# A change to a kernel

A Trainium2 kernel in raw Bass. Each change is traced through the code before it is run; then its result is given, and at the end why.

## The inputs

From the reference program:

~~~python
kernel_name = 'mk_xattn_ffn_d2_seqx_r8_7a8386'
~~~

The reference program's inputs, by name, type and shape:

~~~text
x: float32 [8, 128, 128]
ctx_768: float32 [8, 128, 96]
L0_xattn_Wq: float32 [128, 512]
L0_xattn_Wk: float32 [96, 512]
L0_xattn_Wv: float32 [96, 512]
L0_xattn_Wo: float32 [512, 128]
L0_xattn_bo: float32 [128]
L0_ffn_Wg: float32 [128, 8]
L0_ffn_W1: float32 [8, 128, 256]
L0_ffn_W2: float32 [8, 128, 256]
L0_ffn_W3: float32 [8, 256, 128]
L1_xattn_Wq: float32 [128, 128]
L1_xattn_bq: float32 [128]
L1_xattn_Wk: float32 [96, 128]
L1_xattn_bk: float32 [128]
L1_xattn_Wv: float32 [96, 128]
L1_xattn_bv: float32 [128]
L1_xattn_Wo: float32 [128, 128]
L1_xattn_bo: float32 [128]
L1_ffn_k0: bool [256, 512]
L1_ffn_k1: bool [512, 512]
L1_ffn_k2: bool [512, 128]
L1_ffn_s0: float32 []
L1_ffn_s1: float32 []
L1_ffn_s2: float32 []
~~~

## The kernel

This version passes the check below. Parts that the changes do not touch are left out, as marked.

~~~python
from contextlib import ExitStack
import concourse.bass as bass
from concourse import mybir
F32 = mybir.dt.float32
F32R = mybir.dt.float32r
I32 = mybir.dt.int32
U32 = mybir.dt.uint32
U8 = mybir.dt.uint8
ALU = mybir.AluOpType
ACT = mybir.ActivationFunctionType
X = mybir.AxisListType.X
P = 128
NB = 8
NP = NB // 2
TG = 512
NT = NB * P // TG
C = 128
# ... lines 18 to 22 left out
E = 8
# ... lines 24 to 26 left out
NG = 4
# ... lines 28 to 33 left out
def program(nc, a, out):
    with ExitStack() as ctx:
        def sb(name, shape, dt=F32):
            return ctx.enter_context(nc.sbuf_tensor(name, shape, dt))
        def sem(name):
            return ctx.enter_context(nc.semaphore(name))
        x_sb = sb("x_sb", [P, NB, C])
# ... lines 41 to 44 left out
        warm = sb("warm", [P, 1])
        ctxT = sb("ctxT", [CK1, NB * P])
        ctxT_hi = sb("ctxT_hi", [CK1, NB * P], F32R)
        ctxT_lo = sb("ctxT_lo", [CK1, NB * P], F32R)
        stats = sb("stats", [P, NB, 6])
        meanvar = sb("meanvar", [P, NB, 2])
        ve = sb("ve", [P, NB])
# ... lines 52 to 57 stand in the diff
        w_raw = sb("w_raw", [P, 2, I0])
        wq0, wk0, w12 = w_raw[:, 0, :], w_raw[0:CK, 1, :], w_raw
        wq0_hi = sb("wq0_hi", [C, I0], F32R)
        wq0_lo = sb("wq0_lo", [C, I0], F32R)
        wk0_hi = sb("wk0_hi", [CK1, I0], F32R)
        wk0_lo = sb("wk0_lo", [CK1, I0], F32R)
        wv0 = sb("wv0", [CK, I0])
# ... lines 65 to 77 left out
        wg = sb("wg", [C, E])
        wg_hi = sb("wg_hi", [C, E], F32R)
        wg_lo = sb("wg_lo", [C, E], F32R)
        lg = sb("lg", [P, NB, E])
# ... lines 82 to 84 left out
        iota_e = sb("iota_e", [P, NB, E])
# ... lines 86 to 89 left out
        pick = sb("pick", [P, 2, NB, E])
        picked = sb("picked", [P, 2, NB, E])
        comb = sb("comb", [P, E, NB])
# ... lines 93 to 106 left out
        ones_r = sb("ones_r", [2, TG], F32R)
# ... lines 108 to 112 left out
        part = sb("part", [P, 2, TG], F32R)
        k_st = sb("k_st", [P, NG, NB * P], F32R)
        k_bd = sb("k_bd", [P, 2, NG, 4, P], F32R)
        q_st = sb("q_st", [P, 2, NG, P], F32R)
# ... lines 117 to 128 left out
        scale = sb("scale", [P, 3])
        scale2 = sb("scale2", [P, 3])
        h_c = sb("h_c", [P, 2, F1 // P, TG], F32R)
# ... lines 132 to 134 left out
        lgT = kT0[0:E, 3, :]
# ... lines 136 to 138 left out
        q_all = h_c[:, :, :, :].rearrange("p s k n -> p (s k n)").rearrange("p (g n) -> p g n", g=NG)
# ... lines 140 to 148 left out
        ps = ctx.enter_context(nc.psum_tensor("ps", [P, 8, 512], F32))
        M0 = 6
        NK1 = 2 * NP
        LN_BANK = ((M0, 5), (4, M0 + 1), (3, M0 + 1), (0, M0 + 1))
        ld_x, ld_ctx, ld_v0, ld_w0, ld_w1, ld_d = (sem(n) for n in ("ld_x", "ld_ctx", "ld_v0", "ld_w0", "ld_w1", "ld_d"))
        ld_up = [sem("ld_up0"), sem("ld_up1")]
        ld_down = [sem("ld_down0"), sem("ld_down1")]
        stored = sem("stored")
        const_ok, zeros_ok, split_w0, split_w1, masks = (sem(n) for n in (
            "const_ok", "zeros_ok", "split_w0", "split_w1", "masks"))
# ... lines 159 to 166 stand in the diff
                                    "oT_ps", "oT", "wo", "x"))
        g_T, g_lT, g_ps, g_lg, g_top, g_idx, g_f, g_d, g_e, g_s, g_w, g_pick, g_sel, g_ok = (
            sem("g_" + n) for n in ("T", "lT", "ps", "lg", "top", "idx", "f", "d", "e", "s", "w", "pick", "sel", "ok"))
        b_hi, b_lo, b_h, b_g, b_silu, b_u, b_y, b_acc = (
            sem("b_" + n) for n in ("hi", "lo", "h", "g", "silu", "u", "y", "acc"))
        k1_ps, k1_part, k1_st, v1_ps, v1_ok = (sem(n) for n in ("k1_ps", "k1_part", "k1_st", "v1_ps", "v1_ok"))
        c_q_ps, c_part, c_q, c_k, c_qs, c_v, c_s, c_max, c_sub, c_exp, c_pt_ps, c_pt, c_o, c_ov, c_ovT, c_rs, c_norm, \
            c_oT_ps, c_oT, c_wo, c_x = (
                sem("c_" + n) for n in ("q_ps", "part", "q", "k", "qs", "v", "s", "max", "sub", "exp", "pt_ps", "pt", "o",
                                        "ov", "ovT", "rs", "norm", "oT_ps", "oT", "wo", "x"))
        d_w, d_ps, d_relu_a, d_relu_v, d_yT, d_hi, d_lo, d_lo_p, d_y, d_yT_ps, d_x = (
            sem("d_" + n) for n in ("w", "ps", "relu_a", "relu_v", "yT", "hi", "lo", "lo_p", "y", "yT_ps", "x"))
# ... lines 179 to 185 left out
        def diagonal(j, half, column):
            flat = v_bd[j].rearrange("p h c -> p (h c)")
            first = half * 8 * P + column
            return bass.AP(tensor=flat.tensor, offset=flat.offset + first, ap=[flat.ap[0], [P + 8, 8], [1, 8]])
        block = ctx.enter_context(nc.Block())
        @block.sync
        def _(sp):
            sp.dma_start(ctx_sb[:, :, :], A["ctx_768"].rearrange("b t c -> t b c")).then_inc(ld_ctx, 16)
            sp.dma_start(wv0[:, :], A["L0_xattn_Wv"]).then_inc(ld_v0, 16)
            sp.dma_start(x_sb[:, :, :], A["x"].rearrange("b t c -> t b c")).then_inc(ld_x, 16)
# ... lines 196 to 204 left out
            for dst, src in ((k0_i[:, :, :], A["L1_ffn_k0"].rearrange("(k p) c -> p k c", p=P)),
                             (k1_i[:, :, :], A["L1_ffn_k1"].rearrange("(k p) c -> p k c", p=P)),
                             (k2_i[:, :, :], A["L1_ffn_k2"].rearrange("(k p) c -> p k c", p=P)),
                             (scale[:, 0:1], row(A["L1_ffn_s0"], P)), (scale[:, 1:2], row(A["L1_ffn_s1"], P)),
                             (scale[:, 2:3], row(A["L1_ffn_s2"], P))):
# ... lines 210 to 219 left out
            with sp.Fori(1, E // 2) as i:
# ... lines 221 to 231 left out
        def _(pool):
            step = [0]
            def chain(ins):
                step[0] += 1
                ins.then_inc(pool_step, 1)
                pool.wait_ge(pool_step, step[0])
            def ln_root(s, t):
                pool.wait_ge(ln_seed, s)
                bs = slice(4 * t, 4 * t + 4)
                v, y, h, z = ve[:, bs], rs[:, bs], nt[:, bs], nu[:, bs]
                chain(pool.tensor_tensor(h, y, y, ALU.mult))
                chain(pool.tensor_tensor(h, h, v, ALU.mult))
                chain(pool.tensor_scalar(z, h, -10.0 / 3, None, ALU.add))
                chain(pool.tensor_tensor(z, z, h, ALU.mult))
                chain(pool.tensor_scalar(z, z, 5.0, None, ALU.add))
                chain(pool.tensor_tensor(y, z, y, ALU.mult))
                chain(pool.tensor_tensor(h, y, y, ALU.mult))
                chain(pool.tensor_tensor(h, h, v, ALU.mult))
                chain(pool.tensor_scalar(h, h, -0.5 * 0.375 ** 3, 1.5 * 0.375, ALU.mult, ALU.add))
                pool.tensor_tensor(y, h, y, ALU.mult).then_inc(ln_rs, 1)
            def ln_scale(s, t):
                pool.wait_ge(ln_rs, s)
                for b in range(4 * t, 4 * t + 4):
                    pool.tensor_scalar(xn[:, b, :], x_sb[:, b, :], meanvar[:, b, 0:1], rs[:, b:b + 1],
                                       ALU.subtract, ALU.mult).then_inc(ln_xn, 1)
            pool.memset(ones[:, :], 1.0).then_inc(const_ok, 1)
            chain(pool.memset(ident[:, :], 0.0))
            chain(pool.memset(zero[:, :], 0.0))
# ... lines 260 to 265 left out
            chain(pool.iota(iota_e[:, :, :], [[0, NB], [1, E]], base=0, channel_multiplier=0,
# ... lines 267 to 269 left out
            for w, hi, lo in ((wk0, wk0_hi, wk0_lo), (wq0, wq0_hi, wq0_lo)):
                rows = w.shape[0]
                chain(pool.tensor_copy(hi[0:rows, :], w))
                pool.tensor_tensor(lo[0:rows, :], w, f32(hi[0:rows, :]), ALU.subtract).then_inc(split_w0, 1)
            pool.wait_ge(ld_x, 16)
            for b in range(NB):
                pool.wait_ge(ln_xn, b + 1)
                pool.tensor_tensor(x_sb[:, b, :], x_sb[:, b, :], bo0[:, :], ALU.add).then_inc(xb0, 1)
            pool.wait_ge(ld_w1, 16 * 8)
            def split_repeated(w, hi, lo):
                chain(pool.tensor_copy(stacked(hi), repeated(w)))
                pool.tensor_tensor(stacked(lo), repeated(w), stacked(f32(hi)), ALU.subtract).then_inc(split_w1, 1)
            pool.wait_ge(k0_ps, NC0 * NT)
            split_repeated(wk1, wk1_hi, wk1_lo)
            pool.memset(f32(ones_r[:, :]), 1.0).then_inc(split_w1, 1)
            chain(pool.memset(block_of[:, :], 1.0))
            chain(pool.affine_select(out=block_of[:, :], in_=block_of[:, :], compare_op=ALU.is_ge, fill=0.0, base=0,
                                     pattern=[[-32, 4]], channel_multiplier=1))
            chain(pool.affine_select(out=block_of[:, :], in_=block_of[:, :], compare_op=ALU.is_ge, fill=0.0, base=31,
                                     pattern=[[32, 4]], channel_multiplier=-1))
            def split_expert(e, buf):
                pool.wait_ge(ld_up[buf], (e - buf) * 16 + 32)
                if not isinstance(e, int) or e >= 2:
# ... lines 293 to 300 left out
            pool.tensor_scalar(d1_w[:, :, :], k1_u[:, :, :], 2.0, -1.0, ALU.mult, ALU.add).then_inc(d_w, 1)
            pool.tensor_scalar(d2_w[:, :, :], k2_u[:, :, :], 2.0, -1.0, ALU.mult, ALU.add).then_inc(d_w, 1)
            pool.wait_ge(a_q_ps, 2 * NP)
# ... lines 304 to 312 left out
            with pool.Fori(1, E // 2) as i:
                for buf in range(2):
                    split_expert(i * 2 + buf, buf)
            def stage_k(b, j):
                keys = f32(k_st[:, :, bass.ds(b * P, P)]).unsqueeze(2).to_broadcast([P, NG, 4, P])
                blocks = block_of[:, :].unsqueeze(1).unsqueeze(3).to_broadcast([P, NG, 4, P])
                pool.tensor_tensor(k_bd[:, j, :, :, :], keys, blocks, ALU.mult).then_inc(c_k, 1)
# ... lines 320 to 324 left out
                    pool.tensor_copy(diagonal(j, half, 0), src).then_inc(c_v, 1)
            pool.wait_ge(zeros_ok, 7)
            pool.wait_ge(v1_ok, NT)
            pool.wait_ge(k1_st, 2)
            for j in range(2):
                stage_k(j, j)
                stage_v(j, j)
# ... lines 332 to 338 stand in the diff
                pool.wait_ge(c_s, p * 8 - 4)
                pool.wait_ge(k1_st, NK1)
                stage_k(p * 2, 0)
                pool.wait_ge(c_q, NG * NT)
                stage_q(p * 2, 0)
                pool.wait_ge(c_o, p * 8 - 4)
                stage_v(p * 2, 0)
# ... lines 346 to 351 left out
            ln_scale(3, 0)
# ... lines 353 to 359 left out
        def _(pe):
            def split3(dst, w_hi, w_lo, x_hi, x_lo, start=True, stop=True):
                pe.matmul(dst, w_hi, x_hi, start=start, stop=False)
                pe.matmul(dst, w_hi, x_lo, start=False, stop=False)
                return pe.matmul(dst, w_lo, x_hi, start=False, stop=stop)
            def ln_transposes(s, t):
                for k in range(4):
                    pe.wait_ge(ln_xn, NB * s + 4 * t + k + 1)
                    ins = pe.transpose(ps[:, LN_BANK[s][t], k * P:(k + 1) * P], xn[:, 4 * t + k, :], ident[:, :])
                ins.then_inc(ln_ps, 1)
# ... lines 370 to 385 left out
            def k0_keys(t, k, bank):
                sl = slice(t * TG, (t + 1) * TG)
                split3(ps[:, bank, :], wk0_hi[0:CK, k * P:(k + 1) * P], wk0_lo[0:CK, k * P:(k + 1) * P],
# ... lines 389 to 399 left out
            def a_queries(p):
                for m in range(2):
                    for k in (2 * m, 2 * m + 1):
                        ins = split3(ps[:, M0 + m, (k % 2) * 2 * P:(k % 2 + 1) * 2 * P],
# ... lines 404 to 406 left out
            def a_scores(p, j):
                for h in range(H0):
                    if isinstance(p, int) and p == 0 and j == 0 and h % 4 == 0:
# ... lines 410 to 415 left out
            def a_probs_turn(p, j):
# ... lines 417 to 419 left out
                elif isinstance(p, int) and p == 0:
# ... lines 421 to 433 left out
            def a_out_turn(p, j):
                if isinstance(p, int) and p == NP - 1:
                    pe.wait_ge(v1_ok, 1)
                pe.wait_ge(a_norm, p * 2 + j + 1)
                for k in range(NC0):
                    ins = pe.transpose(ps[:, M0 + j, k * P:(k + 1) * P], o_sb[:, j, k * P:(k + 1) * P], ident[:, :])
                ins.then_inc(a_oT_ps, 1)
            def a_out(p, j):
                pe.wait_ge(a_oT, p * 2 + j + 1)
                for k in range(NC0):
                    ins = pe.matmul(ps[:, M0 + j, 0:C], oT[:, j, k * P:(k + 1) * P], wo0[:, k, :],
                                    start=(k == 0), stop=(k == NC0 - 1))
                ins.then_inc(a_wo, 1)
            def a_step(p, first, last):
                a_probs_turn(p, 0)
                if not last:
                    if first:
# ... lines 451 to 454 left out
                else:
                    pe.wait_ge(a_x, p * 2)
                    for b in range(NB):
                        ins = pe.matmul(ps[:, M0 if b < 4 else 1, (b % 4) * C:(b % 4 + 1) * C],
# ... lines 459 to 477 left out
            pe.wait_ge(ln_lo, 1)
            pe.wait_ge(ln_hi, 1)
# ... lines 480 to 485 left out
            pe.wait_ge(ln_lo, NT)
            pe.wait_ge(ln_hi, NT)
# ... lines 488 to 490 left out
            k0_keys(1, 2, M0)
            k0_keys(1, 3, M0 + 1)
            pe.wait_ge(v0_ok, NB)
            a_step(0, True, False)
            with pe.Fori(1, NP - 1) as p:
                a_step(p, False, False)
            a_step(NP - 1, False, True)
            def k1_keys(i, m):
                for k in range(2):
                    gs, cols = slice((2 * m + k) * P, (2 * m + k + 1) * P), bass.ds(i * 2 * P, 2 * P)
                    ins = split3(ps[:, M0 + m, k * 2 * P:(k + 1) * 2 * P], wk1_hi[:, gs], wk1_lo[:, gs],
                                 ctxT_hi[:, cols], ctxT_lo[:, cols])
# ... lines 503 to 509 stand in the diff
                    v = q * NH + c
                    if not (isinstance(q, int) and q == 0):
                        pe.wait_ge(b_u, v - 1)
                    sl = slice(t * TG, (t + 1) * TG)
                    for half, bank, s in ((0, c, b_h), (HID, 2 + c, b_g)):
                        w = slice(half + c * P, half + (c + 1) * P)
                        split3(ps[:, bank, :], w12_hi[:, buf, w], w12_lo[:, buf, w],
# ... lines 517 to 521 left out
                    for c in range(NH):
                        ins = pe.matmul(ps[:, 4 + slot, k * C:(k + 1) * C], uT[:, slot, c, k * P:(k + 1) * P],
                                        w3[:, buf, c, :], start=(c == 0), stop=(c == NH - 1))
                ins.then_inc(b_y, 1)
            pe.wait_ge(ln_lo, 2 + 1)
            pe.wait_ge(b_lo, 1)
            pe.wait_ge(v1_ok, NT)
# ... lines 529 to 534 stand in the diff
            pe.wait_ge(g_lT, NT)
            for b in range(NB):
# ... lines 537 to 545 stand in the diff
                b_down(i * 4 + 1, 1, 0, i)
                b_hidden(i * 4 + 3, 1, 1)
                k1_keys(i, 1)
                b_down(i * 4 + 2, 0, 1, i)
                pe.wait_ge(b_lo, i * 2 + 3)
# ... lines 551 to 567 stand in the diff
                pe.wait_ge(ln_lo, 2 * NT + t + 1)
                pe.wait_ge(ln_hi, 2 * NT + t + 1)
                if n > NG:
                    pe.wait_ge(c_q, n)
                gs, sl = slice(g * P, (g + 1) * P), slice(t * TG, (t + 1) * TG)
                split3(ps[:, bank, :], wq1_hi[:, gs], wq1_lo[:, gs], xT_hi[:, sl], xT_lo[:, sl], stop=False)
                pe.matmul(ps[:, bank, :], bq1_s[:, gs], ones_r[:, :], start=False, stop=True).then_inc(c_q_ps, 1)
            def c_scores(p, u):
# ... lines 576 to 579 left out
                if isinstance(n, int) and n < 8:
# ... lines 581 to 587 left out
                if not (isinstance(p, int) and n < 4):
# ... lines 589 to 591 left out
            def c_turn(p, u):
                pe.wait_ge(c_exp, p * 8 + (u + 1))
                for h in range(4):
                    ins = pe.transpose(ps[:, 4 + u % 2, h * P:(h + 1) * P], sh1[:, u % 4, h * P:(h + 1) * P], ident[:, :])
                ins.then_inc(c_pt_ps, 1)
            def c_values(p, u, first):
                j, half = u // 4, u % 4 // 2
                pe.wait_ge(c_pt, p * 8 + (u + 1))
                if u % 4 == 0:
                    pe.wait_ge(c_v, p * 4 + (2 * j + 2))
                    if not (first and isinstance(p, int)):
                        pe.wait_ge(c_x, p * 2 + (j - 1))
                    elif j == 1:
                        pe.wait_ge(c_q, NG * NT)
                for h in range(4):
                    hh = 4 * (u % 4) + h
                    ins = pe.matmul(ps[:, M0 + j, half * P:(half + 1) * P], v_bd[j][:, hh, :],
                                    sh1T[:, u % 4, h * P:(h + 1) * P], start=(hh % 8 == 0), stop=(hh % 8 == 7))
                ins.then_inc(c_o, 1)
            def c_tail(b, j, stage):
                if stage == 0:
                    pe.wait_ge(c_ov, b + 1)
                    for half in range(2):
                        ins = pe.transpose(ps[:, M0 + j, (2 + half) * P:(3 + half) * P], ov[:, half * P:(half + 1) * P],
                                           ident[:, :])
                    ins.then_inc(c_ovT, 1)
                elif stage == 1:
                    pe.wait_ge(c_norm, b + 1)
                    pe.transpose(ps[:, M0 + j, 0:P], o1[:, :], ident[:, :]).then_inc(c_oT_ps, 1)
                else:
                    pe.wait_ge(c_oT, b + 1)
                    pe.matmul(ps[:, M0 + j, P:P + C], o1T[:, :], wo1[:, :], start=True, stop=True).then_inc(c_wo, 1)
            def d_unit(n):
                layer, t, m = D_ORDER[n]
                sl, ms = slice(t * TG, (t + 1) * TG), slice(m * P, (m + 1) * P)
                if n == 0:
                    pe.wait_ge(d_w, 3)
                if layer == 0:
                    pe.wait_ge(ln_lo, 3 * NT + t + 1)
                    pe.wait_ge(ln_hi, 3 * NT + t + 1)
# ... lines 632 to 636 left out
                if n >= 4:
                    pe.wait_ge(d_relu_a if n % 2 == 0 else d_relu_v, (n - 4) // 2 + 1)
                for i, (w_, x_) in enumerate(terms):
                    if layer > 0 and i % 2 == 0:
                        made = D_ORDER.index((layer - 1, t, i // 2))
                        pe.wait_ge(d_lo_p if made in (0, 2) else d_lo, made // 2 + 1 if made < 4 else made - 1)
                    ins = pe.matmul(ps[:, (n + 1) % 4, :], w_, x_, start=(i == 0), stop=(i == len(terms) - 1))
# ... lines 644 to 656 stand in the diff
                        c_tail(p * 2, 0, u - 4)
                    if last and u == 4:
                        ln_transposes(3, 0)
                    if last and u >= 6:
                        d_unit(2 * u - 12)
                        d_unit(2 * u - 11)
            pe.wait_ge(masks, 12)
            for n in range(NG):
# ... lines 665 to 672 stand in the diff
            c_step(NP - 1, False, True)
            c_tail(NB - 1, 1, 0)
            c_tail(NB - 1, 1, 1)
            c_tail(NB - 1, 1, 2)
            for n in range(4, len(D_ORDER)):
                if n == 6:
                    ln_transposes(3, 1)
# ... lines 680 to 686 left out
        def _(act):
            def table(function):
                act.activation(warm[:, :], zero[:, :], function)
            def ln_hi_copy(s, t):
                act.wait_ge(ln_ps, NT * s + t + 1)
                sl = slice(t * TG, (t + 1) * TG)
                act.activation(xT_hi[:, sl], ps[:, LN_BANK[s][t], :], ACT.Copy).then_inc(ln_hi, 1)
            for t in range(NT):
                act.wait_ge(ctxT_ps, t + 1)
                act.activation(ctxT[0:CK, t * TG:(t + 1) * TG], ps[0:CK, t, :], ACT.Copy).then_inc(ctxT_f, 1)
            act.wait_ge(const_ok, 3)
            act.wait_ge(ctxT_f, NT)
            for b in range(NB):
                act.wait_ge(v0_ps, b + 1)
                act.activation(v0[:, b, :], ps[:, 4 + b % 2, :], ACT.Copy).then_inc(v0_ok, 1)
                if b < NT:
                    sl = slice(b * TG, (b + 1) * TG)
                    act.activation(ctxT_hi[:, sl], ctxT[:, sl], ACT.Copy).then_inc(ctxT_h, 1)
            ln_hi_copy(0, 0)
            for k in (0, 2):
                act.wait_ge(k0_ps, k + 1)
                act.activation(kT0[:, k, 0:TG], ps[:, k, :], ACT.Copy).then_inc(k0_ok_a, 1)
            ln_hi_copy(0, 1)
            def a_query_copy(n):
                act.wait_ge(zeros_ok, 1)
                for m in range(2):
                    act.wait_ge(a_q_ps, n + m + 1)
                    act.activation(q_od[64:P, 2 * m:2 * m + 2, :],
                                   ps[64:P, M0 + m, :].rearrange("p (k t) -> p k t", k=2), ACT.Copy,
                                   scale=D0 ** -0.5).then_inc(a_qo, 1)
            def a_exp_heads(p, j):
                act.wait_ge(a_max, p * 2 + j + 1)
                for h in range(H0):
                    ins = act.activation(probs[:, j, h, :], ps[:, 2 * j + h // 4, (h % 4) * P:(h % 4 + 1) * P], ACT.Exp,
                                         bias=negmax[:, j, h:h + 1], scale=1.0, accum_out=sums[:, j, h:h + 1])
                ins.then_inc(a_exp, 1)
            def a_oT_copy(p, j):
                act.wait_ge(a_oT_ps, p * 2 + j + 1)
                act.activation(oT[:, j, :], ps[:, M0 + j, :], ACT.Copy).then_inc(a_oT, 1)
            def a_step(p, last):
# ... lines 727 to 730 left out
                act.activation(probsT[:, 1, 4:8, :].rearrange("p h k -> p (h k)"), ps[:, 5, :], ACT.Copy).then_inc(a_pt_a, 1)
                if last:
                    for k in range(NT):
# ... lines 734 to 736 left out
                        act.activation(v1[:, 4 * k:4 * k + 4, :], ps[:, 1 if k else M0, :].rearrange("p (b c) -> p b c", c=C),
                                       ACT.Copy).then_inc(v1_ok, 1)
                a_oT_copy(p, 0)
                a_oT_copy(p, 1)
                if last:
                    ln_hi_copy(1, 0)
# ... lines 743 to 746 left out
            with act.Fori(0, NP - 1) as p:
                a_step(p, False)
            a_step(NP - 1, True)
            table(ACT.Silu)
            def b_silu_step(q):
                for c in range(NH):
                    v = q * NH + c
                    act.wait_ge(b_h, v + 1)
                    if not (isinstance(q, int) and q == 0):
# ... lines 756 to 798 stand in the diff
                act.activation(sh1[:, u % 4, :], sh1[:, u % 4, :], ACT.Exp, scale=D1 ** -0.5).then_inc(c_exp, 1)
            def c_turn_copy(p, u):
                act.wait_ge(c_pt_ps, p * 8 + (u + 1))
                act.activation(sh1T[:, u % 4, :], ps[:, 4 + u % 2, :], ACT.Copy).then_inc(c_pt, 1)
            def c_tail(b, j, stage):
                if stage == 0:
                    act.wait_ge(c_o, b * 4 + 4)
                    act.activation(ov[:, :], ps[:, M0 + j, 0:2 * P], ACT.Copy).then_inc(c_ov, 1)
                elif stage == 2:
                    act.wait_ge(c_oT_ps, b + 1)
                    act.activation(o1T[:, :], ps[:, M0 + j, 0:P], ACT.Copy).then_inc(c_oT, 1)
            def c_step(p, first, last):
                for u in range(8):
                    if u < 3 and not first:
# ... lines 813 to 824 stand in the diff
                layer, t, m = D_ORDER[n]
                act.wait_ge(d_ps, n + 1)
                if n == 0:
                    act.wait_ge(masks, 3)
                act.activation(h_at[layer, t][:, 0, m, :], ps[:, (n + 1) % 4, :], ACT.Relu,
                               scale=scale2[:, layer:layer + 1]).then_inc(d_hi, 1)
                if n % 2 == 0:
                    if n >= 8:
                        act.wait_ge(d_lo, n - 5)
                    act.activation(relu[:, n % 4, :], ps[:, (n + 1) % 4, :], ACT.Relu,
                                   scale=scale2[:, layer:layer + 1]).then_inc(d_relu_a, 1)
            c_exp_unit(0, 0)
            c_exp_unit(0, 1)
            c_turn_copy(0, 0)
            c_step(0, True, False)
            with act.Fori(1, NP - 1) as p:
                c_step(p, False, False)
            c_step(NP - 1, False, True)
            d_evacuate(0)
            c_tail(NB - 1, 1, 0)
            d_evacuate(1)
            c_tail(NB - 1, 1, 2)
            for n in range(2, 16):
                if n == 5:
                    ln_hi_copy(3, 1)
                d_evacuate(n)
            for t in range(NT):
                act.wait_ge(d_ps, 16 + t + 1)
                act.activation(yT[:, t, :], ps[:, 1 + t, :], ACT.Copy, scale=scale[:, 2:3]).then_inc(d_yT, 1)
        @block.vector
        def _(dve):
            nwt = [0]
            def ln_stats(b):
                dve.bn_stats(stats[:, b:b + 1, :].rearrange("p o s -> p (o s)") if isinstance(b, int) else
                             stats[:, bass.ds(b, 1), :].rearrange("p o s -> p (o s)"),
                             x_sb[:, b, :] if isinstance(b, int) else
                             x_sb[:, bass.ds(b, 1), :].rearrange("p o c -> p (o c)")).then_inc(ln_st, 1)
            def newton(ins):
                nwt[0] += 1
                ins.then_inc(ln_nw, 1)
                dve.wait_ge(ln_nw, nwt[0])
            def ln_moments(s, t):
                for b in range(4 * t, 4 * t + 4):
                    dve.wait_ge(ln_st, NB * s + b + 1)
                    dve.bn_aggr(meanvar[:, b, :], stats[:, b, :]).then_inc(ln_mv, 1)
            def ln_guess(s, t):
                bs = slice(4 * t, 4 * t + 4)
                ln_moments(s, t)
                dve.wait_ge(ln_mv, NB * s + 4 * t + 4)
                newton(dve.tensor_scalar(ve[:, bs], meanvar[:, bs, 1], EPS, None, ALU.add))
                newton(dve.tensor_scalar(nt[:, bs].bitcast(I32), ve[:, bs].bitcast(I32), 1, None, ALU.logical_shift_right))
                ins = dve.tensor_scalar(rs[:, bs].bitcast(I32), nt[:, bs].bitcast(I32), -1.0, float(RSQRT_SEED), ALU.mult, ALU.add)
                return ins
            def ln_seed_pool(s, t):
                ln_guess(s, t).then_inc(ln_seed, 1)
            def ln_root(s, t):
                bs = slice(4 * t, 4 * t + 4)
                newton(ln_guess(s, t))
                newton(dve.tensor_tensor(nt[:, bs], rs[:, bs], rs[:, bs], ALU.mult))
                newton(dve.tensor_tensor(nu[:, bs], nt[:, bs], ve[:, bs], ALU.mult))
                newton(dve.scalar_tensor_tensor(nt[:, bs], nu[:, bs], -10.0 / 3, nu[:, bs], ALU.add, ALU.mult))
                newton(dve.scalar_tensor_tensor(rs[:, bs], nt[:, bs], 5.0, rs[:, bs], ALU.add, ALU.mult))
                newton(dve.tensor_tensor(nt[:, bs], rs[:, bs], rs[:, bs], ALU.mult))
                newton(dve.scalar_tensor_tensor(nu[:, bs], nt[:, bs], -0.5 * 0.375 ** 3, ve[:, bs], ALU.mult, ALU.mult))
                newton(dve.scalar_tensor_tensor(rs[:, bs], nu[:, bs], 1.5 * 0.375, rs[:, bs], ALU.add, ALU.mult))
            def ln_scale(t):
                for b in range(4 * t, 4 * t + 4):
                    dve.tensor_scalar(xn[:, b, :], x_sb[:, b, :], meanvar[:, b, 0:1], rs[:, b:b + 1],
                                      ALU.subtract, ALU.mult).then_inc(ln_xn, 1)
            def ln_low(s, t):
                dve.wait_ge(ln_hi, NT * s + t + 1)
                sl = slice(t * TG, (t + 1) * TG)
                dve.tensor_tensor(xT_lo[:, sl], ps[:, LN_BANK[s][t], :], f32(xT_hi[:, sl]), ALU.subtract).then_inc(ln_lo, 1)
# ... lines 898 to 901 left out
            ln_scale(0)
            for t in range(NT):
                dve.wait_ge(ctxT_h, t + 1)
                sl = slice(t * TG, (t + 1) * TG)
                dve.tensor_tensor(ctxT_lo[:, sl], ctxT[:, sl], f32(ctxT_hi[:, sl]), ALU.subtract).then_inc(ctxT_ok, 1)
            ln_root(0, 1)
            ln_scale(1)
            def k0_copy(t, k, bank):
                dve.wait_ge(k0_ps, NC0 * t + k + 1)
                dve.tensor_copy(kT0[:, k, t * TG:(t + 1) * TG], ps[:, bank, :]).then_inc(k0_ok_v, 1)
            ln_low(0, 0)
            k0_copy(0, 1, 1)
            k0_copy(0, 3, 3)
            def small_weights():
                dve.wait_ge(ld_d, 16 * 6)
                dve.tensor_tensor(d0_w[:, :], k0_u[:, 0, :], k0_u[:, 1, :], ALU.subtract).then_inc(d_w, 1)
                dve.tensor_scalar(scale2[:, :], scale[:, :], 2.0, None, ALU.mult).then_inc(masks, 1)
                dve.wait_ge(masks, 1)
                dve.tensor_scalar(scale2[:, 0:1], scale2[:, 0:1], 2.0, None, ALU.mult).then_inc(masks, 1)
                dve.wait_ge(ld_w0, 16 * 5)
                dve.tensor_copy(wg_hi[:, :], wg[:, :]).then_inc(masks, 1)
                dve.wait_ge(masks, 3)
                dve.tensor_tensor(wg_lo[:, :], wg[:, :], f32(wg_hi[:, :]), ALU.subtract).then_inc(masks, 1)
            def stack_masks():
                dve.wait_ge(const_ok, 4)
                dve.tensor_scalar(bit_i[:, 0:1], row_i[:, :], 4, 1, ALU.logical_shift_right, ALU.bitwise_and).then_inc(masks, 1)
                dve.tensor_scalar(bit_i[:, 1:2], row_i[:, :], 3, 1, ALU.logical_shift_right, ALU.bitwise_and).then_inc(masks, 1)
                dve.tensor_scalar(bit_i[:, 2:3], row_i[:, :], 0, 1, ALU.logical_shift_right, ALU.bitwise_and).then_inc(masks, 1)
                dve.wait_ge(masks, 7)
                dve.tensor_copy(is_lo[:, :], bit_i[:, :]).then_inc(masks, 1)
                dve.wait_ge(masks, 8)
                dve.tensor_scalar(sign[:, :], is_lo[:, :], -2.0, 1.0, ALU.mult, ALU.add).then_inc(masks, 1)
                dve.wait_ge(masks, 9)
                dve.wait_ge(ld_w1, 16 * 8)
                dve.tensor_scalar(bq1_r[:, :], bq1[:, :], sign[0:2, 2:3], None, ALU.mult).then_inc(masks, 1)
                dve.wait_ge(masks, 10)
                dve.scalar_tensor_tensor(bq1_p[:, :], bq1[:, :], is_lo[0:2, 2:3], f32(bq1_r[:, :]), ALU.mult, ALU.add).then_inc(masks, 1)
                dve.wait_ge(masks, 11)
                dve.tensor_copy(stacked(bq1_s), repeated(bq1_p)).then_inc(masks, 1)
            def a_query_copy(n):
                for m in range(2):
                    dve.wait_ge(a_q_ps, n + m + 1)
                    dve.tensor_scalar(q_ev[0:64, 2 * m:2 * m + 2, :],
                                      ps[0:64, M0 + m, :].rearrange("p (k t) -> p k t", k=2), D0 ** -0.5, None,
                                      ALU.mult).then_inc(a_qe, 1)
# ... lines 947 to 955 left out
            def a_normalise(p, j):
# ... lines 957 to 960 left out
                dve.tensor_tensor(o_sb[:, j, :].rearrange("p (h d) -> p h d", d=D0),
                                  ps[:, 2 * j, :].rearrange("p (h d) -> p h d", d=D0),
                                  rsum[:, j, :].unsqueeze(2).to_broadcast([P, H0, D0]), ALU.mult).then_inc(a_norm, 1)
            def a_residual(p, j):
                dve.wait_ge(a_wo, p * 2 + j + 1)
                xs = x_sb[:, bass.ds(p * 2 + j, 1), :].rearrange("p o c -> p (o c)")
                dve.tensor_tensor(xs, ps[:, M0 + j, 0:C], xs, ALU.add).then_inc(a_x, 1)
            def a_step(p, first, last):
                a_probsT_copy(p, 0)
                if first:
# ... lines 971 to 985 left out
                else:
                    dve.wait_ge(ln_rs, 1)
                    ln_scale(0)
                a_residual(p, 0)
                if last:
                    ln_low(1, 0)
                a_residual(p, 1)
            a_query_copy(0)
            ln_low(0, 1)
# ... lines 995 to 999 left out
            k0_copy(1, 2, M0)
            k0_copy(1, 3, M0 + 1)
            dve.wait_ge(xb0, NB)
            a_step(0, True, False)
            with dve.Fori(1, NP - 1) as p:
                a_step(p, False, False)
            a_step(NP - 1, False, True)
# ... lines 1007 to 1010 left out
            ln_scale(1)
            ln_low(1, 1)
            def b_gate(q, slot):
                for c in range(NH):
# ... lines 1015 to 1017 left out
                    dve.tensor_tensor(uT[:, slot, c, :], ps[:, 2 + c, :], silu[:, c, :], ALU.mult).then_inc(b_u, 1)
            def b_add(q, slot, e, t, before):
                dve.wait_ge(b_y, q + 1)
                dve.wait_ge(b_acc, before)
                for k in range(4):
                    b = 4 * t + k
                    ins = dve.scalar_tensor_tensor(x_sb[:, b, :], ps[:, 4 + slot, k * C:(k + 1) * C],
                                                   comb[:, bass.ds(e, 1), b:b + 1].rearrange("p o b -> p (o b)"),
# ... lines 1026 to 1037 stand in the diff
            for b in range(NB):
                dve.max(top[:, b, :], lg[:, b, :]).then_inc(g_top, 1)
            for b in range(NB):
                dve.wait_ge(g_top, b + 1)
                dve.max_index(topi[:, b, :], top[:, b, :], lg[:, b, :]).then_inc(g_idx, 1)
            dve.wait_ge(g_top, NB)
            dve.tensor_tensor(gd[:, :], top[:, :, 1], top[:, :, 0], ALU.subtract).then_inc(g_d, 1)
            dve.wait_ge(g_idx, NB)
# ... lines 1046 to 1048 left out
            dve.tensor_scalar(gw[:, 0, :], gw[:, 1, :], -1.0, 1.0, ALU.mult, ALU.add).then_inc(g_w, 1)
            dve.wait_ge(g_f, 1)
            dve.wait_ge(g_w, 2)
            for k in range(2):
                dve.tensor_tensor(pick[:, k, :, :], iota_e[:, :, :], topf[:, :, k:k + 1].to_broadcast([P, NB, E]),
                                  ALU.is_equal).then_inc(g_pick, 1)
            for k in range(2):
                dve.wait_ge(g_pick, k + 1)
                dve.tensor_tensor(picked[:, k, :, :], pick[:, k, :, :], gw[:, k, :].unsqueeze(2).to_broadcast([P, NB, E]),
                                  ALU.mult).then_inc(g_sel, 1)
            dve.wait_ge(g_sel, 2)
            for t in range(NT):
                bs = slice(4 * t, 4 * t + 4)
                dve.tensor_tensor(comb[:, :, bs].rearrange("p e b -> p b e"), picked[:, 0, bs, :], picked[:, 1, bs, :],
# ... lines 1063 to 1069 stand in the diff
                b_gate(q + 3, 1)
                k1_stack(i, 1)
                b_add(q + 2, 0, e + 1, 0, q + 3)
# ... lines 1073 to 1080 stand in the diff
            b_add(q + 2, 0, E - 1, 0, q + 3)
            dve.wait_ge(b_acc, q + 5)
            for b in range(4):
                ln_stats(b)
            b_gate(q + 3, 1)
            ln_root(2, 0)
# ... lines 1087 to 1093 stand in the diff
            def c_query_stack(n):
                g, t = n % NG, n // NG
                dve.wait_ge(c_part, n + 1)
                dve.scalar_tensor_tensor(q_all[:, g, t * TG:(t + 1) * TG], ps[:, g if t == 0 else M0 + 1, :],
                                         is_lo[:, 0:1], f32(part[:, n % 2, :]), ALU.mult, ALU.add).then_inc(c_q, 1)
            ln_seed_pool(2, 1)
            for n in range(NG):
                c_query_stack(n)
            def c_shift(p, u):
# ... lines 1103 to 1106 left out
                if not (isinstance(p, int) and n < 4):
# ... lines 1108 to 1111 left out
            def c_tail(b, j, stage):
                if stage == 1:
                    dve.wait_ge(c_ovT, b + 1)
                    o = ps[:, M0 + j, 2 * P:4 * P].rearrange("p (a s h d) -> p a s h d", a=2, s=2, d=D1)
                    dve.reciprocal(rsum1[:, :].rearrange("p (a h) -> p a h", a=2), o[:, :, 1, :, 0]).then_inc(c_rs, 1)
                    dve.wait_ge(c_rs, b + 1)
                    dve.tensor_tensor(o1[:, :].rearrange("p (a h d) -> p a h d", a=2, d=D1), o[:, :, 0, :, :],
                                      rsum1[:, :].rearrange("p (a h) -> p a h", a=2).unsqueeze(3)
                                      .to_broadcast([P, 2, 8, D1]), ALU.mult).then_inc(c_norm, 1)
                elif stage == 3:
                    dve.wait_ge(c_wo, b + 1)
                    xs = x_sb[:, bass.ds(b, 1), :].rearrange("p o c -> p (o c)")
                    dve.tensor_tensor(xs, ps[:, M0 + j, P:P + C], xs, ALU.add).then_inc(c_x, 1)
                    dve.wait_ge(c_x, b + 1)
                    ln_stats(b)
            def c_step(p, first, last):
# ... lines 1128 to 1147 stand in the diff
                c_step(p, False, False)
            c_step(NP - 1, False, True)
            def d_whole(n):
                dve.wait_ge(d_hi, n + 1)
                if n >= 8:
                    dve.wait_ge(d_lo, n - 5)
                layer = D_ORDER[n][0]
                dve.tensor_scalar(relu[:, n % 4, :], ps[:, (n + 1) % 4, :], scale2[:, layer:layer + 1], 0.0,
                                  ALU.mult, ALU.max).then_inc(d_relu_v, 1)
# ... lines 1157 to 1169 left out
            ln_scale(1)
            for n in range(4, 16):
                if n == 5:
                    ln_low(3, 1)
# ... lines 1174 to 1176 left out
            for t in range(NT):
                dve.wait_ge(d_yT_ps, t + 1)
                dve.tensor_tensor(fin[:, t, :], ps[:, 4 + t, :],
                                  x_sb[:, 4 * t:4 * t + 4, :].rearrange("p b c -> p (b c)"), ALU.add).then_inc(d_x, 1)
# ... lines 1181 to 1203 left out
~~~

## The check

Each version is built for the chip and then run in the instruction-level simulator with its race detector on. The run must end, and the outputs must be finite and agree with the reference within bounds. A version can fail by a data race, a semaphore race, a deadlock, NaN or inf, wrong values, a read of memory that it has not written, or a refusal by the build. The simulator fills memory that was never written with NaN and refuses most reads of bytes that still belong to an earlier tile. The race detector takes semaphore waits and drains, with what follows from them, as order. Queue order serves between TensorE's matmuls and transposes, except in the row-tile case below; on another engine it does not order a compute instruction's write after an earlier compute instruction's read, whatever the distance. It also counts as data races, when nothing orders them, two engines on one PSUM bank and 32-partition quadrant, reads included; two matmuls from different row tiles of one tiling mode into one bank and quadrant; and two Pool instructions in which different Q7 cores both read or both write the same 16 partitions, the cores being counted from each operand's start partition. A wait on an engine's compute instruction covers its earlier compute instructions. Most reads of SBUF or PSUM bytes last written under another tensor's name are refused, padding included.

## Change 1, to the kernel above

~~~diff
--- before.py
+++ after.py
@@ -52,6 +52,7 @@
         rs = sb("rs", [P, NB])
         nt = sb("nt", [P, NB])
         nu = sb("nu", [P, NB])
+        nm = sb("nm", [P, NB])
         xn = sb("xn", [P, NB, C])
         xT_hi = sb("xT_hi", [P, NB * P], F32R)
         xT_lo = sb("xT_lo", [P, NB * P], F32R)
@@ -159,8 +160,8 @@
         pool_step = sem("pool_step")
         ctxT_ps, ctxT_f, ctxT_h, ctxT_ok = (sem(n) for n in ("ctxT_ps", "ctxT_f", "ctxT_h", "ctxT_ok"))
         k0_ps, k0_ok_a, k0_ok_v, v0_ps, v0_ok = (sem(n) for n in ("k0_ps", "k0_ok_a", "k0_ok_v", "v0_ps", "v0_ok"))
-        ln_st, ln_mv, ln_nw, ln_seed, ln_rs, ln_xn, ln_ps, ln_hi, ln_lo = (sem(n) for n in (
-            "ln_st", "ln_mv", "ln_nw", "ln_seed", "ln_rs", "ln_xn", "ln_ps", "ln_hi", "ln_lo"))
+        ln_st, ln_mv, ln_nw, ln_seed, ln_rs, ln_nm, ln_xn, ln_ps, ln_hi, ln_lo = (sem(n) for n in (
+            "ln_st", "ln_mv", "ln_nw", "ln_seed", "ln_rs", "ln_nm", "ln_xn", "ln_ps", "ln_hi", "ln_lo"))
         xb0, xb1 = sem("xb0"), sem("xb1")
         a_q_ps, a_qe, a_qo, a_s, a_max, a_exp, a_pt_ps, a_pt_v, a_pt_a, a_o, a_rs, a_norm, a_oT_ps, a_oT, a_wo, a_x = (
             sem("a_" + n) for n in ("q_ps", "qe", "qo", "s", "max", "exp", "pt_ps", "pt_v", "pt_a", "o", "rs", "norm",
@@ -332,7 +333,9 @@
             for b in range(NB):
                 if b == 4:
                     ln_root(2, 1)
-                    ln_scale(2, 1)
+                    pool.wait_ge(ln_rs, 2)
+                    chain(pool.tensor_tensor(nm[:, 4:NB], meanvar[:, 4:NB, 0], rs[:, 4:NB], ALU.mult))
+                    pool.tensor_scalar(nm[:, 4:NB], nm[:, 4:NB], -1.0, None, ALU.mult).then_inc(ln_nm, 1)
                 pool.wait_ge(ln_xn, 2 * NB + b + 1)
                 pool.tensor_tensor(x_sb[:, b, :], x_sb[:, b, :], bo1[:, :], ALU.add).then_inc(xb1, 1)
             with pool.Fori(1, NP) as p:
@@ -503,7 +506,7 @@
                 ins.then_inc(k1_ps, 1)
             pe.wait_ge(masks, 12)
             def gate_logits(t):
-                split3(ps[0:E, M0 if t == 0 else 4, :], wg_hi[:, :], wg_lo[:, :],
+                split3(ps[0:E, 5 - t, :], wg_hi[:, :], wg_lo[:, :],
                        xT_hi[:, t * TG:(t + 1) * TG], xT_lo[:, t * TG:(t + 1) * TG]).then_inc(g_T, 1)
             def b_hidden(q, buf, t, chunks=range(NH)):
                 for c in chunks:
@@ -529,6 +532,8 @@
             b_hidden(0, 0, 0)
             gate_logits(0)
             ln_transposes(1, 1)
+            pe.wait_ge(split_w1, 3)
+            k1_keys(0, 0)
             pe.wait_ge(ln_lo, 2 * NT)
             gate_logits(1)
             b_hidden(1, 0, 1, (0,))
@@ -537,9 +542,7 @@
                 ins = pe.transpose(ps[:, 5, b * E:(b + 1) * E], lgT[:, b * P:(b + 1) * P], ident[0:E, 0:E])
             ins.then_inc(g_ps, 1)
             b_hidden(1, 0, 1, (1,))
-            pe.wait_ge(split_w1, 3)
             with pe.Fori(0, NP - 1) as i:
-                k1_keys(i, 0)
                 b_down(i * 4, 0, 0, i)
                 pe.wait_ge(b_lo, i * 2 + 2)
                 b_hidden(i * 4 + 2, 1, 0)
@@ -551,17 +554,17 @@
                 b_hidden(i * 4 + 4, 0, 0)
                 b_down(i * 4 + 3, 1, 1, i)
                 b_hidden(i * 4 + 5, 0, 1)
+                k1_keys(i + 1, 0)
             q = 2 * E - 4
-            k1_keys(NP - 1, 1)
             b_down(q, 0, 0, NP - 1)
             pe.wait_ge(b_lo, E)
             b_hidden(q + 2, 1, 0)
             b_down(q + 1, 1, 0, NP - 1)
             b_down(q + 2, 0, 1, NP - 1)
             b_hidden(q + 3, 1, 1)
-            k1_keys(NP - 1, 0)
             b_down(q + 3, 1, 1, NP - 1)
             ln_transposes(2, 0)
+            k1_keys(NP - 1, 1)
             def c_queries(n):
                 g, t = n % NG, n // NG
                 bank = g if t == 0 else M0 + 1
@@ -644,13 +647,15 @@
                 ins.then_inc(d_ps, 1)
             def c_step(p, first, last):
                 for u in range(8):
-                    if first and u < 4:
+                    if first and 2 <= u < 4:
                         c_queries(NG + u)
                     if not (last and u + 3 >= 8):
                         c_scores(p, u + 3)
                     if not (last and u == 7):
                         c_turn(p, u + 1)
                     c_values(p, u, first)
+                    if first and u < 2:
+                        c_queries(NG + u)
                     if u < 3 and not first:
                         c_tail(p * 2 - 1, 1, u)
                     if 4 <= u < 7:
@@ -665,8 +670,9 @@
                 c_queries(n)
             for u in range(3):
                 c_scores(0, u)
+            c_turn(0, 0)
+            pe.wait_ge(k1_st, NK1)
             ln_transposes(2, 1)
-            c_turn(0, 0)
             c_step(0, True, False)
             with pe.Fori(1, NP - 1) as p:
                 c_step(p, False, False)
@@ -756,43 +762,47 @@
                         act.wait_ge(b_u, v - 1)
                     act.activation(silu[:, c, :], ps[:, c, :], ACT.Silu).then_inc(b_silu, 1)
             def k1_signed(i, m):
-                act.wait_ge(k1_ps, i * 2 + (m + 1) if not isinstance(i, int) else NK1 - m)
+                act.wait_ge(k1_ps, i * 2 + (m + 1))
                 act.activation(part[:, m, :], ps[:, M0 + m, :], ACT.Copy, scale=sign[:, 1:2]).then_inc(k1_part, 1)
             def gate_copy(t):
                 act.wait_ge(g_T, t + 1)
-                act.activation(lgT[:, t * TG:(t + 1) * TG], ps[0:E, M0 if t == 0 else 4, :], ACT.Copy).then_inc(g_lT, 1)
+                act.activation(lgT[:, t * TG:(t + 1) * TG], ps[0:E, 5 - t, :], ACT.Copy).then_inc(g_lT, 1)
             b_silu_step(0)
             ln_hi_copy(1, 1)
             gate_copy(0)
+            act.wait_ge(masks, 12)
+            k1_signed(0, 0)
             gate_copy(1)
             b_silu_step(1)
             act.wait_ge(g_d, 1)
             act.activation(gw[:, 1, :], gd[:, :], ACT.Sigmoid).then_inc(g_w, 1)
             table(ACT.Silu)
-            act.wait_ge(masks, 12)
             with act.Fori(0, NP - 1) as i:
-                k1_signed(i, 0)
                 b_silu_step(i * 4 + 2)
                 b_silu_step(i * 4 + 3)
                 k1_signed(i, 1)
                 b_silu_step(i * 4 + 4)
                 b_silu_step(i * 4 + 5)
-            k1_signed(NP - 1, 1)
+                k1_signed(i + 1, 0)
             b_silu_step(2 * E - 2)
             b_silu_step(2 * E - 1)
             table(ACT.Exp)
-            k1_signed(NP - 1, 0)
             def c_query_signed(n):
                 act.wait_ge(c_q_ps, n + 1)
                 if n >= 2:
                     act.wait_ge(c_q, n - 1)
                 else:
-                    act.wait_ge(k1_st, NK1 - n)
+                    act.wait_ge(k1_st, NK1 - 1 + n)
                 act.activation(part[:, n % 2, :], ps[:, n if n < NG else M0 + 1, :], ACT.Copy,
                                scale=sign[:, 0:1]).then_inc(c_part, 1)
             ln_hi_copy(2, 0)
+            k1_signed(NP - 1, 1)
             for n in range(NG):
                 c_query_signed(n)
+            act.wait_ge(ln_nm, 1)
+            for b in range(4, NB):
+                act.activation(xn[:, b, :], x_sb[:, b, :], ACT.Identity, bias=nm[:, b:b + 1],
+                               scale=rs[:, b:b + 1]).then_inc(ln_xn, 1)
             ln_hi_copy(2, 1)
             def c_exp_unit(p, u):
                 act.wait_ge(c_sub, p * 8 + (u + 1))
@@ -813,12 +823,14 @@
                         c_tail(p * 2 - 1, 1, u)
                     if 4 <= u < 7:
                         c_tail(p * 2, 0, u - 4)
-                    if first and u < 4:
+                    if first and 2 <= u < 4:
                         c_query_signed(NG + u)
                     if not (last and u + 2 >= 8):
                         c_exp_unit(p, u + 2)
                     if not (last and u == 7):
                         c_turn_copy(p, u + 1)
+                    if first and u < 2:
+                        c_query_signed(NG + u)
                     if last and u == 4:
                         ln_hi_copy(3, 0)
             def d_evacuate(n):
@@ -1026,12 +1038,13 @@
                                                    x_sb[:, b, :], ALU.mult, ALU.add)
                 ins.then_inc(b_acc, 1)
             def k1_stack(i, m):
-                dve.wait_ge(k1_part, i * 2 + (m + 1) if not isinstance(i, int) else NK1 - m)
+                dve.wait_ge(k1_part, i * 2 + (m + 1))
                 dve.scalar_tensor_tensor(k_st[:, 2 * m:2 * m + 2, bass.ds(i * 2 * P, 2 * P)],
                                          ps[:, M0 + m, :].rearrange("p (g n) -> p g n", g=2), is_lo[:, 1:2],
                                          f32(part[:, m, :]).rearrange("p (g n) -> p g n", g=2),
                                          ALU.mult, ALU.add).then_inc(k1_st, 1)
             b_gate(0, 0)
+            k1_stack(0, 0)
             dve.wait_ge(g_ps, 1)
             dve.tensor_copy(lg[:, :, :].rearrange("p b e -> p (b e)"), ps[:, 5, 0:NB * E]).then_inc(g_lg, 1)
             dve.wait_ge(g_lg, 1)
@@ -1063,7 +1076,6 @@
                                   ALU.add).then_inc(b_acc, 1)
             with dve.Fori(0, NP - 1) as i:
                 q, e = i * 4, i * 2
-                k1_stack(i, 0)
                 b_add(q, 0, e, 0, q + 1)
                 b_gate(q + 2, 0)
                 b_add(q + 1, 1, e, 1, q + 2)
@@ -1073,8 +1085,8 @@
                 b_gate(q + 4, 0)
                 b_add(q + 3, 1, e + 1, 1, q + 4)
                 b_gate(q + 5, 1)
+                k1_stack(i + 1, 0)
             q = 2 * E - 4
-            k1_stack(NP - 1, 1)
             b_add(q, 0, E - 2, 0, q + 1)
             b_gate(q + 2, 0)
             b_add(q + 1, 1, E - 2, 1, q + 2)
@@ -1087,7 +1099,7 @@
             ln_scale(0)
             b_add(q + 3, 1, E - 1, 1, q + 4)
             ln_low(2, 0)
-            k1_stack(NP - 1, 0)
+            k1_stack(NP - 1, 1)
             dve.wait_ge(b_acc, q + 6)
             for b in range(4, NB):
                 ln_stats(b)
@@ -1128,20 +1140,22 @@
                 for u in range(8):
                     if u < 4 and not first:
                         c_tail(p * 2 - 1, 1, u)
-                    if first and u < 4:
+                    if first and 2 <= u < 4:
                         c_query_stack(NG + u)
                     if u >= 4:
                         c_tail(p * 2, 0, u - 4)
                     if not (last and u + 3 >= 8):
                         c_shift(p, u + 3)
+                    if first and u < 2:
+                        c_query_stack(NG + u)
                     if last and u == 0:
                         ln_seed_pool(3, 0)
                     if last and u == 4:
                         ln_low(3, 0)
             c_shift(0, 0)
-            ln_low(2, 1)
             c_shift(0, 1)
             c_shift(0, 2)
+            ln_low(2, 1)
             dve.wait_ge(xb1, NB)
             c_step(0, True, False)
             with dve.Fori(1, NP - 1) as p:
~~~

### Trace

1. The diff, hunk by hunk.
   - New SBUF `nm` [128, 8] and new semaphore `ln_nm`.
   - Pool: `ln_scale(2, 1)` becomes a wait on `ln_rs` 2, then `nm[:, 4:8]` as mean*rs, then times -1 with `ln_nm`.
   - Gate logits t=0 move from bank 6 to bank 5; t=1 stays in bank 4.
   - PE: `k1_keys(0, 0)` moves before gate logits 1, `k1_keys(i + 1, 0)` to the loop end, `k1_keys(NP - 1, 1)` after `ln_transposes(2, 0)`.
   - PE `c_step`: queries 4 and 5 come after `c_values`, queries 6 and 7 before.
   - PE: `c_turn(0, 0)` and a wait on `k1_st` 8 now precede `ln_transposes(2, 1)`.
   - ACT: `k1_signed` is reordered to match, `masks` is waited on earlier, and `xn[:, 4..7]` is computed on ACT.
   - DVE: `k1_stack` is reordered, `ln_low(2, 1)` moves after three shifts, and the query stacks are reordered.

2. `nm` operands. Does anything read `nm` before it is written? Pool writes columns 4..7 in place, with `chain` between its two instructions. ACT reads `nm[:, b:b+1]` for b=4..7 after `act.wait_ge(ln_nm, 1)`. That wait covers Pool's earlier `rs` writes and, through `ln_seed`, the DVE moments and `x_sb`. The Trainium skill's ScalarE page gives func(scale*in+bias) with [128,1] pointer operands, so rs*x - mean*rs is the same normalisation. It closes.

3. `ln_xn` now has a third writer. DVE's `ln_scale(0)` brings it to 20. ACT's four increments give 21..24, behind `ln_nm`, behind `ln_seed` 2, which DVE issues after `ln_scale(0)`. Pool's in-place add on block b waits for 16+b+1, which for b=4 is 21, so ACT has read that block. The old `xn[:, 4..7]` was read by `ln_transposes(1, 1)`, and ACT waited for that in `ln_hi_copy(1, 1)`. It closes.

4. Gate logits in bank 5. Is an older reader still there? ACT's `probsT` copy of bank 5 comes before `ln_hi_copy(1, 0)`. PE waits for `ln_lo` 3, and that increment follows `ln_hi` 3. The later transposes into bank 5 wait for `g_lT` NT, after both gate copies. It closes.

5. `k1_keys(0, 0)` writes bank 6. The last reader is `a_residual(3, 0)`, which DVE runs before `ln_low(1, 0)`; PE's `ln_lo` 3 covers it. The producer of `split_w1` 3 lies partly in left-out lines, so its independence from the PE work moved after this wait is not printed.

6. k1 counts. Prologue (0,0) gives 1. Trip i=0: (0,1) gives 2 and (1,0) gives 3. Trip i=1: 4 and 5. Trip i=2: 6 and 7. Tail (3,1) gives 8. `i * 2 + (m + 1)` yields 1, 2, 3, up to 8 in the same order on PE, ACT and DVE. Pool's `k1_st` 2 still means both halves of i=0. `c_query_signed` waits for 7 then 8, for `part` slots 0 and 1, matching the new last writers.

7. Reuse of bank 6 and `part[:, 0]` in the loop. Before `k1_keys(i + 1, 0)`, PE's `b_hidden(4i+5)` waits, for c=1, for `b_u` 8i+10. That is `b_gate(4i+4)`, after `k1_stack(i, 0)` on DVE. ACT's silu step makes the same wait. At i=0 this is 10; at i=2 it is 26. It closes.

8. Bank 7 in the tail. `k1_keys(3, 1)` follows reads by `k1_stack(2, 1)`, which ended inside trip 2. `ln_transposes(2, 1)` then overwrites bank 7 after `pe.wait_ge(k1_st, NK1)`, value 8. Query 4 waits for `ln_lo` 6, the LN read of that bank. Query 5 waits for `c_q` 5. Values for j=1 wait for `c_q` 8, and all queries are issued by u=3. No conflict appears.

9. The moved `c_turn(0, 0)`. Can its wait be met at its new place? PE order is now `c_scores(0, 0..2)`, `c_turn(0, 0)`, `pe.wait_ge(k1_st, NK1)`, `ln_transposes(2, 1)`. `c_turn(0, 0)` opens with `pe.wait_ge(c_exp, p * 8 + (u + 1))`, which is `c_exp` >= 1. The increment is in ACT's `c_exp_unit`: `.then_inc(c_exp, 1)`.

10. ACT order on this stretch: `ln_hi_copy(2, 0)`, `k1_signed(3, 1)`, `c_query_signed(0..3)`, `act.wait_ge(ln_nm, 1)`, four Identity activations, `ln_hi_copy(2, 1)`. Only later, after the function definitions, comes `c_exp_unit(0, 0)`. `ln_hi_copy(2, 1)` opens with `act.wait_ge(ln_ps, NT * s + t + 1)`, which is 2*2+1+1 = 6.

11. Who supplies `ln_ps` 6? Each `ln_transposes` call adds one: (0,0), (0,1), (1,0), (1,1), (2,0) make 5. The sixth is `ln_transposes(2, 1)`, which PE holds behind `c_turn(0, 0)`. So PE waits for `c_exp` 1, behind ACT's wait for `ln_ps` 6, behind PE. Waits block their own instruction stream, so neither side can skip ahead.

12. Does another increment break the cycle? In the printed code only `c_exp_unit` raises `c_exp`, and its first call follows `ln_hi_copy(2, 1)`. Only `ln_transposes` raises `ln_ps`. DVE's `c_shift(0, 0)` before `ln_low(2, 1)` supplies `c_sub`, but ACT never reaches the instruction that uses it. The old order had PE transpose first and turn second, which met both waits.

13. Weighing. The accesses in steps 2 to 8 show no fault, apart from one count whose producer is partly left out. The cycle in steps 9 to 12 uses printed lines only, has no timing dependence, and is met on every schedule. The forecast is that the run stops with PE on `c_exp` and ACT on `ln_ps`.

Verdict before the run: it deadlocks (chance of passing: 3 in 100).

### Result

The version deadlocked.

~~~text
DeadlockException: Deadlock detected!
simulate(): machine quiescent with 20 timeline(s) still parked — deadlock:
  core 0 I-117: parked on SemWait { wait: SyncWait { sync_type: semaphore, id: 212, ant_name: Some("d_x"), wait_mode: sem_ge_imm, wait_value: Some(1), wait_reg: None }, receive_overhead_ns: 0 }
  core 0 I-1326: parked on SemWait { wait: SyncWait { sync_type: semaphore, id: 190, ant_name: Some("c_exp"), wait_mode: sem_ge_imm, wait_value: Some(1), wait_reg: None }, receive_overhead_ns: 29 }
  core 0 I-2208: parked on SemWait { wait: SyncWait { sync_type: semaphore, id: 133, ant_name: Some("ln_ps"), wait_mode: sem_ge_imm, wait_value: Some(6), wait_reg: None }, receive_overhead_ns: 8 }
[cut]
~~~

## Trying a fix

Steps 9 to 12 found this fault: I-1326 waits for `c_exp` 1 as PE does in `c_turn(0, 0)`, and I-2208 for `ln_ps` 6 as ACT does in `ln_hi_copy(2, 1)`. A repair can issue `c_exp_unit(0, 0)` before that copy, which keeps the change's PE order.

~~~diff
--- before.py
+++ after.py
@@ -804,5 +804,4 @@
                 act.activation(xn[:, b, :], x_sb[:, b, :], ACT.Identity, bias=nm[:, b:b + 1],
                                scale=rs[:, b:b + 1]).then_inc(ln_xn, 1)
-            ln_hi_copy(2, 1)
             def c_exp_unit(p, u):
                 act.wait_ge(c_sub, p * 8 + (u + 1))
@@ -847,4 +846,5 @@
                                    scale=scale2[:, layer:layer + 1]).then_inc(d_relu_a, 1)
             c_exp_unit(0, 0)
+            ln_hi_copy(2, 1)
             c_exp_unit(0, 1)
             c_turn_copy(0, 0)
~~~

DVE runs `c_shift(0, 0)` before `ln_low(2, 1)`, so ACT's first exponential needs no second-half transpose. `c_exp` 1 then frees PE, which raises `ln_ps` 6, and ACT's copy frees `ln_low(2, 1)`. Counts and data stay the same. The risks are a bank conflict or wait in left-out lines of `c_scores` and `c_shift`, or a later fault that the deadlock hid. The printed `c_step` orders match across the engines, so a pass is likely. Chance of passing: 85 in 100.

The patched version passed the check.

The run confirms that the patched version ends and agrees with the reference in the simulator; it was not run on a chip. The patch cures the fault: the cycle is gone and no wait was added or loosened. It keeps the whole change and gives up only ACT's copy ahead of its first exponential. Another place to mend is PE, with `ln_transposes(2, 1)` ahead of `c_turn(0, 0)`; that was not run.

## Why change 1 failed

The decisive rule is that each engine's stream runs in order, and a wait holds everything behind it. Before the change PE transposed first and turned afterwards, which suited ACT's order of copy first and exponential second.

A chip would hang too: the Trainium skill's page on debugging hangs lists unsatisfiable semaphore waits as a cause, and this cycle needs no particular timing.

The trace in hindsight. The forecast of the deadlock was right, and steps 9 to 12 decided it. Recounted, the k1 counts run 1, then 2 and 3, 4 and 5, 6 and 7, then 8, and the loop waits on `b_u` are 10 at i=0 and 26 at i=2. Step 5 rested on left-out lines for the third `split_w1` increment. The patched version keeps that moved wait and passes, so the doubt is settled for the check, as are the moves of banks and of `xn` in steps 2 to 8.

To carry over. When a change swaps two blocks on one engine, list the waits in each and find where the other engines issue the increments that meet them. If the increment that the block now first needs stands, directly or through further engines, behind a wait that only the block now second can meet, and no other increment meets either wait, the engines deadlock.
